# A change to a kernel

A Trainium2 kernel in raw Bass. Each change is traced through the code before it is run; then its result is given, and at the end why.

## The inputs

From the reference program:

~~~python
kernel_name = 'mk_prb_d1_jaxref_r8_fafdae'
_drawn_inputs = setup_inputs
def setup_inputs(seed: int=0):
    np.random.seed(seed)
    _w = jnp.asarray
    def _L0_attn_setup():
        import jax, jax.numpy as jnp
        import numpy as np
        import math
        FEATURE_DIM = 16
        NUM_HEADS = 16
        HIDDEN = 128
        HEAD_DIM = HIDDEN // NUM_HEADS
        EPS = 1e-12
        IU, JU = np.triu_indices(FEATURE_DIM, 1)
        RD = math.sqrt(FEATURE_DIM)
        RRD = math.sqrt(RD)
        R2 = math.sqrt(2.0)
        def taylor_feature_map(x):
            x2 = x[..., :, None] * x[..., None, :]
            off = x2[..., IU, JU]
            diag = jnp.square(x)
            ones = jnp.ones_like(x[..., :1])
            return jnp.concatenate([ones, x / RRD, diag / (RD * R2), off / RD], axis=-1)
        key = jax.random.key(seed)
        k0, k1, k2, k3, k4 = jax.random.split(key, 5)
        b, t = (2, 64)
        s = 1.0 / math.sqrt(HIDDEN)
        return {'hidden_states': jax.random.normal(k0, (b, t, HIDDEN), jnp.float32), 'Wq': jax.random.normal(k1, (NUM_HEADS * FEATURE_DIM, HIDDEN), jnp.float32) * s, 'Wk': jax.random.normal(k2, (NUM_HEADS * FEATURE_DIM, HIDDEN), jnp.float32) * s, 'Wv': jax.random.normal(k3, (HIDDEN, HIDDEN), jnp.float32) * s, 'Wo': jax.random.normal(k4, (HIDDEN, HIDDEN), jnp.float32) * s}
    _L0_attn_in = _L0_attn_setup()
    def _L0_ffn_setup():
        import jax, jax.numpy as jnp
        import numpy as np
        B, F, D, H, E, K = (4, 256, 128, 256, 8, 2)
        key = jax.random.key(seed)
        ks = jax.random.split(key, 9)
        sc = lambda k, shape, fan_in: jax.random.normal(k, shape, jnp.float32) * fan_in ** (-0.5)
        return {'x': jax.random.normal(ks[0], (B, F, D), jnp.float32), 'rw1': sc(ks[1], (D, D), D), 'rb1': jnp.zeros((D,), jnp.float32), 'rw2': sc(ks[2], (D, E), D), 'rb2': jnp.zeros((E,), jnp.float32), 'ew1': sc(ks[3], (E, D, H), D), 'eb1': jnp.zeros((E, H), jnp.float32), 'ew2': sc(ks[4], (E, H, D), H), 'eb2': jnp.zeros((E, D), jnp.float32)}
    _L0_ffn_in = _L0_ffn_setup()
    _d = {'L0_attn_hidden_states': _L0_attn_in['hidden_states'], 'L0_attn_Wq': _L0_attn_in['Wq'], 'L0_attn_Wk': _L0_attn_in['Wk'], 'L0_attn_Wv': _L0_attn_in['Wv'], 'L0_attn_Wo': _L0_attn_in['Wo'], 'L0_ffn_rw1': _L0_ffn_in['rw1'], 'L0_ffn_rb1': _L0_ffn_in['rb1'], 'L0_ffn_rw2': _L0_ffn_in['rw2'], 'L0_ffn_rb2': _L0_ffn_in['rb2'], 'L0_ffn_ew1': _L0_ffn_in['ew1'], 'L0_ffn_eb1': _L0_ffn_in['eb1'], 'L0_ffn_ew2': _L0_ffn_in['ew2'], 'L0_ffn_eb2': _L0_ffn_in['eb2']}
    _x0 = _d['L0_attn_hidden_states']
    _d['L0_attn_hidden_states'] = jax.random.normal(jax.random.fold_in(jax.random.key(seed), 1), (8, 256, 128), dtype=_x0.dtype)
    del _x0
    return _d
def setup_inputs(seed=0):
    import zlib
    import numpy as np
    out = dict(_drawn_inputs(seed))
    spreads = {'L0_ffn_rb1': (0.0, 0.1),
     'L0_ffn_rb2': (0.0, 0.1),
     'L0_ffn_eb1': (0.0, 0.377),
     'L0_ffn_eb2': (0.0, 0.1)}
    factors = {}
    for name, (base, spread) in spreads.items():
        noise = np.random.default_rng([zlib.crc32(name.encode()), seed]).standard_normal(out[name].shape)
        drawn = base * np.exp(spread * noise) if base else spread * noise
        out[name] = jnp.asarray(drawn.astype(out[name].dtype))
    for name, factor in factors.items():
        out[name] = (out[name] * factor).astype(out[name].dtype)
    return out
~~~

## The kernel

This version passes the check below. Parts that the changes do not touch are left out, as marked.

~~~python
from contextlib import ExitStack
import concourse.bass as bass
from concourse import mybir
F32 = mybir.dt.float32
F32R = mybir.dt.float32r
BF16 = mybir.dt.bfloat16
I32 = mybir.dt.int32
U32 = mybir.dt.uint32
ALU = mybir.AluOpType
ACT = mybir.ActivationFunctionType
P = 128
RD = 4.0
EPS_LN = 1e-5
EPS_DEN = 1e-12
def fused_layer(nc, x, wqT, wkT, wvT, woT, rw1, rb1, rw2, rb2, ew1, eb1, ew2, eb2, out):
    B, TB, D = x.shape
    NT = TB // P
    TILES = B * NT
    FD = 16
    H = wqT.shape[1] // FD
    HD = D // H
    HD1 = HD + 1
    E, _, HID = ew1.shape
    NC = HID // P
    PAIRS = H // 2
    NG = H * FD // P
# ... lines 27 to 30 left out
    SW = TB + P
    VG = 32
# ... lines 33 to 35 left out
    out_v = out.rearrange("b (t p) d -> p (b t) d", p=P)
    parts_d = nc.dram_tensor("parts_scratch", (2, 2 * 3, H * FD, TB), BF16, kind="Internal").ap()
    gate_d = nc.dram_tensor("gate_scratch", (2, E, TB), F32, kind="Internal").ap()
    with ExitStack() as ctx:
        def sb(name, shape, dt=F32):
            return ctx.enter_context(nc.sbuf_tensor(name, shape, dt))
        def bank(name, shape):
            return ctx.enter_context(nc.psum_tensor(name, shape, F32))
        def sem(name):
            return ctx.enter_context(nc.semaphore(name))
        ident = sb("ident", [P, P])
        before = sb("before", [P, TB])
        ones = sb("ones", [1, P])
        iota8 = sb("iota8", [P, E])
        den_row = sb("den_row", [P, 8, VG])
        wq_f = sb("wq_f", [P, H * FD])
        wk_f = sb("wk_f", [P, H * FD])
        wv_f = sb("wv_f", [P, D])
        wo_f = sb("wo_f", [P, D])
        rw1_f = sb("rw1_f", [P, D])
        rw2_f = sb("rw2_f", [P, E])
# ... lines 57 to 63 stand in the diff
        wqk_lo = sb("wqk_lo", [P, 2, H * FD], F32R)
        wv_hi = sb("wv_hi", [P, 8, VG], F32R)
        wv_lo = sb("wv_lo", [P, 8, VG], F32R)
        rw1_hi = sb("rw1_hi", [P, D], F32R)
        rw1_lo = sb("rw1_lo", [P, D], F32R)
        ew1_hi = sb("ew1_hi", [P, E, HID], F32R)
        ew1_lo = sb("ew1_lo", [P, E, HID], F32R)
        ew2_hi = sb("ew2_hi", [P, E * NC, D], F32R)
        ew2_lo = sb("ew2_lo", [P, E * NC, D], F32R)
        x_all = sb("x_all", [P, TILES, D])
# ... lines 74 to 76 left out
        inv_var = sb("inv_var", [P, TILES])
        rstd0 = sb("rstd0", [P, TILES])
# ... lines 79 to 85 stand in the diff
        k_stack = sb("k_stack", [KS, 2, H, TB], BF16)
        v_pad = sb("v_pad", [P, 2, NT, 8, VG])
# ... lines 88 to 104 stand in the diff
        top = sb("top", [P, NT, 8])
        topi = sb("topi", [P, NT, 8], U32)
# ... lines 107 to 116 left out
        ps_o = bank("ps_o", [P, 512])
        ps_y = bank("ps_y", [P, 2, TB])
        ps_t = bank("ps_t", [P, 512])
        ps_q = bank("ps_q", [P, 2, TB])
# ... lines 121 to 130 left out
        ew2_lo_done = sem("ew2_lo_done")
# ... lines 132 to 134 left out
        residual_ready = sem("residual_ready")
# ... lines 136 to 146 left out
        gateT_ready = sem("gateT_ready")
        gate_stored = sem("gate_stored")
# ... lines 149 to 155 stand in the diff
        part_m_done = sem("part_m_done")
        parts_ready = sem("parts_ready")
# ... lines 158 to 160 left out
        square_done = sem("square_done")
        mask_done = sem("mask_done")
# ... lines 163 to 175 stand in the diff
        out_psum = sem("out_psum")
        moe_added = sem("moe_added")
# ... lines 178 to 180 left out
        out_ready = sem("out_ready")
        out_stored = sem("out_stored")
# ... lines 183 to 191 left out
        def wait_used(eng, what, n):
            if not isinstance(n, int) or n > 0:
                eng.wait_ge(what, n)
        block = ctx.enter_context(nc.Block())
        @block.sync
        def _(sp):
            for g in range(4):
                n = TILES // 4
                sp.dma_start(x_all[:, g * n:(g + 1) * n, :], x_v[:, g * n:(g + 1) * n, :]).then_inc(x_in[g], 16)
            sp.dma_start(ew1_f[:, :, :], ew1.rearrange("e d h -> d e h")).then_inc(ew1_in, 16)
            sp.dma_start(ew2_f[:, :, :], ew2.rearrange("e (c p) d -> p (e c) d", p=P)).then_inc(ew2_in, 16)
            def store_parts(b, r):
                wait_used(sp, stack_in, b * (16 * STACK_DMAS))
                for g in range(NG):
                    sp.nop(nofuse=True)
                    sp.wait_ge(parts_ready, b * NG + (g + 1))
                    sp.nop(nofuse=True)
                    sp.dma_start(parts_d[r, :, g * P:(g + 1) * P, :].rearrange("n p t -> p n t"),
                                 parts[:, g, :, :, :].rearrange("p m s t -> p (m s) t")).then_inc(parts_stored, 16)
            def load_stacks(b, r, used):
                sp.wait_ge(parts_stored, (b + 1) * (16 * NG))
                sp.nop(nofuse=True)
                wait_used(sp, s_psum, used)
                sp.nop(nofuse=True)
                for stack, m, slots in ((q_stack, 0, Q_SLOTS), (k_stack, 1, K_SLOTS)):
                    for n, part in enumerate(slots):
                        sp.dma_start(stack[n * FD:(n + 1) * FD, r, :, :],
                                     parts_d[r, 3 * m + part, :, :].rearrange("(h f) t -> f h t", f=FD)
                                     ).then_inc(stack_in, 16)
            def spread_gate(b, r, used):
                sp.wait_ge(gateT_ready, b + 1)
                sp.nop(nofuse=True)
                wait_used(sp, gate_in, b * 16)
                sp.nop(nofuse=True)
# ... lines 226 to 252 stand in the diff
            pool.memset(ident[:, :], 0.0).then_inc(const_step, 1)
            pool.memset(before[:, :], 1.0).then_inc(const_step, 1)
            pool.memset(ones[:, :], 1.0).then_inc(const_step, 1)
            pool.memset(den_row[:, :, :], 0.0).then_inc(const_step, 1)
            pool.wait_ge(const_step, 4)
            pool.affine_select(out=ident[:, :], in_=ident[:, :], compare_op=ALU.not_equal, fill=1.0,
                               base=0, pattern=[[-1, P]], channel_multiplier=1).then_inc(const_step, 1)
            pool.affine_select(out=before[:, 0:P], in_=before[:, 0:P], compare_op=ALU.is_ge, fill=0.0,
                               base=0, pattern=[[1, P]], channel_multiplier=-1).then_inc(const_step, 1)
            pool.memset(den_row[:, :, HD:2 * HD1:HD1], 1.0).then_inc(const_step, 1)
            for w in (wv_hi, wv_lo):
                pool.memset(w[:, :, :].bitcast(F32), 0.0).then_inc(const_step, 1)
            pool.memset(v_b[:, :, :, :, :], 0.0).then_inc(const_step, 1)
            pool.iota(iota8[:, :], pattern=[[1, E]], base=0, channel_multiplier=0,
# ... lines 267 to 292 stand in the diff
                pool.wait_ge(ew2_hi_done, e + 1)
# ... lines 294 to 325 stand in the diff
            def split_hi(e):
                act.activation(ew1_hi[:, e, :], ew1_f[:, e, :], ACT.Copy).then_inc(ew1_hi_done, 1)
                act.activation(ew2_hi[:, NC * e:NC * (e + 1), :], ew2_f[:, NC * e:NC * (e + 1), :],
                               ACT.Copy).then_inc(ew2_hi_done, 1)
            def xT(b, r):
                act.wait_ge(xT_psum, b + 1)
                act.activation(xT_hi[:, r, :], ps_t[:, 0:TB], ACT.Copy).then_inc(xT_hi_done, 1)
            def part_h(b, g):
                act.wait_ge(q_psum, b * NG + (g + 1))
# ... lines 335 to 340 stand in the diff
            def tanh(b):
                act.wait_ge(route_step, b * ROUTE_STEPS + 7)
# ... lines 343 to 361 stand in the diff
                if k % HALF == 0:
                    wait_used(act, pv_done, b * 2 - 1 + k // HALF)
                act.activation(w_att[:, k, :, :], ps_s[:, :, 0:SW], ACT.Square, bias=1.0,
# ... lines 365 to 371 stand in the diff
                last.then_inc(silu_done, 1)
            def leave(b):
# ... lines 374 to 382 stand in the diff
                act.activation(yT[:, :], ps_q[:, 0, :], ACT.Copy).then_inc(yT_ready, 1)
# ... lines 384 to 405 stand in the diff
            for g in range(4):
                dve.wait_ge(x_in[g], 16)
                for t in range(g * TILES // 4, (g + 1) * TILES // 4):
                    last = dve.bn_stats(stats[:, t, :], x_all[:, t, :])
            last.then_inc(ln_step, 1)
            dve.wait_ge(ln_step, 1)
            for t in range(TILES):
                last = dve.bn_aggr(mv[:, t, :], stats[:, t, :])
            last.then_inc(den_step, 1)
            dve.wait_ge(den_step, 1)
            dve.tensor_scalar(var_eps[:, :], mv[:, :, 1], EPS_LN, None, ALU.add).then_inc(ln_step, 1)
# ... lines 417 to 419 left out
            dve.tensor_tensor(newton[:, :], rstd0[:, :], rstd0[:, :], ALU.mult).then_inc(ln_step, 1)
            dve.wait_ge(ln_step, 4)
            dve.tensor_tensor(newton[:, :], newton[:, :], var_eps[:, :], ALU.mult).then_inc(ln_step, 1)
            dve.wait_ge(ln_step, 5)
            dve.tensor_scalar(newton[:, :], newton[:, :], -0.5, 1.5, ALU.mult, ALU.add).then_inc(ln_step, 1)
            dve.wait_ge(ln_step, 6)
            dve.tensor_tensor(rstd[:, :], rstd0[:, :], newton[:, :], ALU.mult).then_inc(ln_step, 1)
            dve.wait_ge(ln_step, 7)
            def normalise(b, r):
                for t in range(NT):
                    dve.tensor_scalar(xn[:, r, t, :], x_all[:, bass.ds(b * NT + t, 1), :].squeeze(1),
                                      mv[:, bass.ds(b * NT + t, 1), 0:1].squeeze(1),
                                      rstd[:, bass.ds(b * NT + t, 1)],
                                      ALU.subtract, ALU.mult).then_inc(xn_ready, 1)
# ... lines 434 to 444 left out
            for hi, lo, w in pairs:
                dve.tensor_tensor(lo, w, hi.bitcast(F32), ALU.subtract).then_inc(w_split, 1)
            def xT(b, r):
                dve.wait_ge(xT_hi_done, b + 1)
                dve.tensor_tensor(xT_lo[:, r, :], ps_t[:, 0:TB], xT_hi[:, r, :].bitcast(F32),
# ... lines 450 to 457 stand in the diff
                    dve.wait_ge(route_step, b * ROUTE_STEPS + n)
                dve.wait_ge(lg_psum, b + 1)
                dve.tensor_copy(lg[:, :, :].rearrange("p t e -> p (t e)"), ps_t[:, 0:NT * E]).then_inc(lg_read, 1)
                dve.wait_ge(lg_read, b + 1)
                dve.nop(nofuse=True)
# ... lines 463 to 475 left out
            def route_weigh(b, r):
                dve.wait_ge(tanh_done, b + 1)
                dve.tensor_scalar(w12[:, :, 0], th[:, :], 0.5, 0.5, ALU.mult, ALU.add)
                dve.tensor_scalar(w12[:, :, 1], th[:, :], -0.5, 0.5, ALU.mult, ALU.add).then_inc(route_step, 1)
                dve.wait_ge(route_step, b * ROUTE_STEPS + 8)
                dve.tensor_tensor(hotw[:, :, :, :].rearrange("p t j e -> p (t j) e"),
                                  hot[:, :, :, :].rearrange("p t j e -> p (t j) e"),
                                  w12[:, :, :].rearrange("p t j -> p (t j)").unsqueeze(2).to_broadcast([P, NT * 2, E]),
                                  ALU.mult).then_inc(route_step, 1)
                dve.wait_ge(route_step, b * ROUTE_STEPS + 9)
                dve.tensor_tensor(gate[:, r, :, :], hotw[:, :, 0, :], hotw[:, :, 1, :],
# ... lines 487 to 516 stand in the diff
                    "p g (i d) -> p g i d", d=HD1)
                dve.tensor_scalar(den[:, :, :], num[:, :, :, HD], 2 * EPS_DEN, None, ALU.add).then_inc(den_step, 1)
                dve.wait_ge(den_step, b * 2 + 2)
                dve.reciprocal(rden[:, :, :], den[:, :, :]).then_inc(den_step, 1)
                dve.wait_ge(den_step, b * 2 + 3)
# ... lines 522 to 567 stand in the diff
                pe.matmul(dst, lhs[0], rhs[0], start=start, stop=False, **kw)
                pe.matmul(dst, lhs[0], rhs[1], start=False, stop=False, **kw)
# ... lines 570 to 578 stand in the diff
            def r1(b, r):
                pe.wait_ge(xT_lo_done, b + 1)
                mm3(ps_t[:, 0:TB], (rw1_hi[:, :], rw1_lo[:, :]), xT_of(r)).then_inc(r1_psum, 1)
            def logits(b, r):
                pe.wait_ge(r1_ready, b + 1)
                for t in range(NT):
                    pe.matmul(ps_t[:, t * E:(t + 1) * E], r1T[:, r, t * P:(t + 1) * P], rw2_f[:, :],
                              start=True, stop=False)
                    last = pe.matmul(ps_t[:, t * E:(t + 1) * E], ones[0:1, :], rb2_r[:, :], start=False, stop=True)
                last.then_inc(lg_psum, 1)
            def v(b, r):
                pe.wait_ge(lg_read, b + 1)
                w = [s[:, :, :].rearrange("p g c -> p (g c)") for s in (wv_hi, wv_lo)]
                for t in range(NT):
                    last = mm3(ps_t[:, t * TB:(t + 1) * TB], xT_of(r, slice(t * P, (t + 1) * P)), w)
                last.then_inc(v_psum, 1)
            def gate_T(b, r):
                pe.wait_ge(v_ready, b + 1)
                pe.wait_ge(gate_ready, b + 1)
                for t in range(NT):
# ... lines 599 to 607 stand in the diff
                    last = mm3(ps_q[:, m, :], w, xT_of(r))
                last.then_inc(q_psum, 1)
            def scores(b, r, k):
                wait_used(pe, square_done, b * PAIRS + k)
                for j in range(2):
                    h = 2 * k + j
                    pe.matmul(ps_s[:, j, 0:TB], k_stack[:, r, h, 0:P], q_stack[:, r, h, :], start=True, stop=True)
                    last = pe.matmul(ps_s[:, j, TB:SW], k_stack[:, r, h, P:TB], q_stack[:, r, h, P:TB],
                                     start=True, stop=True)
                last.then_inc(s_psum, 1)
            def prefix_v(b, r):
                wait_used(pe, yn_ready, b)
                for a in range(2):
                    va = [v_pad[:, r, t, 4 * a:4 * (a + 1), :].rearrange("p g c -> p (g c)") for t in range(NT)]
                    pe.matmul(ps_y[:, a, :], va[0], before[:, :], start=(a == 0), stop=False, skip_group_check=True)
# ... lines 623 to 630 stand in the diff
                            k = HALF * half + g
                            if j == 0:
                                w = v_pad[:, r, t, k, 0:HD1]
                            else:
                                w = v_b[:, r, t, k, :]
                            dst = ps_y[VG * g:VG * g + HD1 * (j + 1), half, t * P:TB]
                            last = pe.matmul(dst, w, w_att[:, k, j, cols], start=False,
                                             stop=(half == 1 and j == 1 and t == 1), skip_group_check=True)
                last.then_inc(pv_done, 1)
            def hidden(b, r, e):
                wait_used(pe, silu_done, b * E + max(e - 1, 0))
                for c in range(NC):
# ... lines 643 to 659 stand in the diff
                pe.wait_ge(rest_done, b_groups(b))
                for t in range(NT):
                    for a in range(2):
                        last = pe.transpose(ps_q[:, t, a * P:(a + 1) * P], yn[:, a, t * P:(t + 1) * P], ident[:, :])
# ... lines 664 to 675 stand in the diff
                for t in range(NT):
                    last = pe.transpose(ps_q[:, 0, t * P:(t + 1) * P], y[:, t, :], ident[:, :])
                last.then_inc(yT_psum, 1)
            def attention_out(b):
                pe.wait_ge(yT_ready, b + 1)
                for t in range(NT):
                    last = pe.matmul(ps_q[:, 0, t * D:(t + 1) * D], yT[:, t * P:(t + 1) * P], wo_f[:, :],
# ... lines 683 to 689 stand in the diff
            logits(0, 0)
            for g in range(NG):
                qk(0, 0, g)
            v(0, 0)
            gate_T(0, 0)
            def batch(b, r, has_last, has_next):
# ... lines 696 to 743 stand in the diff
    import concourse.bacc as bacc
    from concourse.bass_utils import run_bass_kernel_spmd
    g = {k: np.asarray(v) for k, v in inputs.items()}
    A, M = "L0_attn_", "L0_ffn_"
    E, _, HID = g[M + "ew1"].shape
    laid = {
        "x": g[A + "hidden_states"],
        "wqT": g[A + "Wq"].T, "wkT": g[A + "Wk"].T, "wvT": g[A + "Wv"].T, "woT": g[A + "Wo"].T,
        "rw1": g[M + "rw1"], "rb1": g[M + "rb1"].reshape(-1, 1),
# ... lines 753 to 759 stand in the diff
    for name, a in laid.items():
# ... lines 761 to 766 left out
~~~

## The check

Each version is built for the chip and then run in the instruction-level simulator with its race detector on. The run must end, and the outputs must be finite and agree with the reference within bounds. A version can fail by a data race, a semaphore race, a deadlock, NaN or inf, wrong values, a read of memory that it has not written, or a refusal by the build. The simulator fills memory that was never written with NaN and refuses most reads of bytes that still belong to an earlier tile.

## Change 1, to the kernel above

~~~diff
--- before.py
+++ after.py
@@ -57,7 +57,7 @@
         rb1_c = sb("rb1_c", [P, 1])
         rb2_r = sb("rb2_r", [1, E])
         eb1_c = sb("eb1_c", [P, E * NC])
-        eb2_r = sb("eb2_r", [E, D])
+        eb2_c = sb("eb2_c", [P, E])
         ew1_f = sb("ew1_f", [P, E, HID])
         ew2_f = sb("ew2_f", [P, E * NC, D])
         wqk_hi = sb("wqk_hi", [P, 2, H * FD], F32R)
@@ -79,7 +79,6 @@
         newton = sb("newton", [P, TILES])
         rstd = sb("rstd", [P, TILES])
         xn = sb("xn", [P, 2, NT, D])
-        acc = sb("acc", [P, 2, NT, D])
         xT_hi = sb("xT_hi", [P, 2, TB], F32R)
         xT_lo = sb("xT_lo", [P, 2, TB], F32R)
         q_stack = sb("q_stack", [KS, 2, H, TB], BF16)
@@ -88,17 +87,17 @@
         v_b = sb("v_b", [P, 2, NT, 8, 2 * HD1])
         r1T = sb("r1T", [P, 2, TB])
         gate = sb("gate", [P, 2, NT, E])
+        oT = sb("oT", [P, 2, TB])
         gate_b = sb("gate_b", [P, 2, E, TB])
         parts = sb("parts", [P, NG, 2, 3, TB], BF16)
-        rest = sb("rest", [P, 2, TB])
+        rest = sb("rest", [P, NG, 2, TB])
         gateT = sb("gateT", [E, TB])
         w_att = sb("w_att", [P, PAIRS, 2, SW])
         yn = sb("yn", [P, 2, TB])
         y = sb("y", [P, NT, D])
         yT = sb("yT", [P, TB])
-        oT = sb("oT", [P, TB])
         h_f = sb("h_f", [P, 2, NC, TB])
-        h_g = sb("h_g", [P, 2, NC, TB])
+        weighed = sb("weighed", [P, 2, TB])
         h_hi = sb("h_hi", [P, 2, NC, TB], F32R)
         h_lo = sb("h_lo", [P, 2, NC, TB], F32R)
         lg = sb("lg", [P, NT, E])
@@ -149,7 +148,6 @@
         gate_in = sem("gate_in")
         v_psum = sem("v_psum")
         v_ready = sem("v_ready")
-        v_b_ready = sem("v_b_ready")
         q_psum = sem("q_psum")
         part_h_done = sem("part_h_done")
         rest_done = sem("rest_done")
@@ -163,13 +161,12 @@
         pv_done = sem("pv_done")
         h_psum = sem("h_psum")
         silu_done = sem("silu_done")
-        h_g_done = sem("h_g_done")
         h_hi_done = sem("h_hi_done")
         h_lo_done = sem("h_lo_done")
-        eb2_done = sem("eb2_done")
         o_psum = sem("o_psum")
+        o_weighed = sem("o_weighed")
+        o_added = sem("o_added")
         yn_ready = sem("yn_ready")
-        oT_ready = sem("oT_ready")
         num_psum = sem("num_psum")
         den_step = sem("den_step")
         y_ready = sem("y_ready")
@@ -226,27 +223,27 @@
                 sp.dma_start(gate_d[r, :, :], gateT[:, :]).then_inc(gate_stored, 16)
                 sp.wait_ge(gate_stored, (b + 1) * 16)
                 sp.nop(nofuse=True)
-                wait_used(sp, h_g_done, used)
+                wait_used(sp, o_weighed, used)
                 sp.nop(nofuse=True)
                 sp.dma_start(gate_b[:, r, :, :].rearrange("p e t -> p (e t)"),
                              gate_d[r:r + 1, :, :].rearrange("o e t -> o (e t)").to_broadcast([P, E * TB])
                              ).then_inc(gate_in, 16)
-            def store(b, r):
+            def store(b):
                 sp.wait_ge(out_ready, b + 1)
                 sp.nop(nofuse=True)
-                sp.dma_start(out_v[:, bass.ds(b * NT, NT), :], acc[:, r, :, :]).then_inc(out_stored, 16)
+                sp.dma_start(out_v[:, bass.ds(b * NT, NT), :], x_all[:, bass.ds(b * NT, NT), :]).then_inc(out_stored, 16)
             store_parts(0, 0)
             load_stacks(0, 0, 0)
             spread_gate(0, 0, 0)
             def batch(b, r, has_last, has_next):
-                if has_last:
-                    store(b - 1, 1 - r)
                 if has_next:
                     store_parts(b + 1, 1 - r)
                     load_stacks(b + 1, 1 - r, b * PAIRS)
                     spread_gate(b + 1, 1 - r, b * E)
+                if has_last:
+                    store(b - 1)
             for_batches(sp, batch)
-            store(B - 1, 1)
+            store(B - 1)
             sp.wait_ge(out_stored, 16 * B)
         @block.gpsimd
         def _(pool):
@@ -267,26 +264,13 @@
                       allow_small_or_imprecise_dtypes=True).then_inc(const_step, 1)
             def residual(b, r):
                 pool.wait_ge(xn_ready, NT * (b + 1))
-                pool.tensor_tensor(acc[:, r, :, :], x_all[:, bass.ds(b * NT, NT), :], xn[:, r, :, :],
-                                   ALU.add).then_inc(residual_ready, 1)
-            def parts_ml(b, g):
-                pool.wait_ge(rest_done, b * NG + (g + 1))
-                pool.nop(nofuse=True)
-                pool.tensor_copy(parts[:, g, :, 1, :], rest[:, :, :]).then_inc(part_m_done, 1)
+                pool.tensor_tensor(x_all[:, bass.ds(b * NT, NT), :], x_all[:, bass.ds(b * NT, NT), :],
+                                   xn[:, r, :, :], ALU.add).then_inc(residual_ready, 1)
+            def part_l(b, g):
                 pool.wait_ge(part_m_done, b * NG + (g + 1))
-                pool.tensor_tensor(parts[:, g, :, 2, :], rest[:, :, :], parts[:, g, :, 1, :],
+                pool.tensor_tensor(parts[:, g, :, 2, :], rest[:, g, :, :], parts[:, g, :, 1, :],
                                    ALU.subtract).then_inc(parts_ready, 1)
-            def spread_v(b, r):
-                pool.wait_ge(v_ready, b + 1)
-                pool.nop(nofuse=True)
-                pool.tensor_copy(v_b[:, r, :, :, HD1:2 * HD1].rearrange("p t g d -> p (t g) d"),
-                                 v_pad[:, r, :, :, HD1:2 * HD1].rearrange("p t g d -> p (t g) d")
-                                 ).then_inc(v_b_ready, 1)
-            residual(0, 0)
-            for g in range(NG):
-                parts_ml(0, g)
-            spread_v(0, 0)
-            for e in range(E):
+            def low_weights(e):
                 pool.wait_ge(ew1_hi_done, e + 1)
                 pool.tensor_tensor(ew1_lo[:, e, :], ew1_f[:, e, :], ew1_hi[:, e, :].bitcast(F32),
                                    ALU.subtract).then_inc(ew1_lo_done, 1)
@@ -294,32 +278,44 @@
                 pool.tensor_tensor(ew2_lo[:, NC * e:NC * (e + 1), :], ew2_f[:, NC * e:NC * (e + 1), :],
                                    ew2_hi[:, NC * e:NC * (e + 1), :].bitcast(F32),
                                    ALU.subtract).then_inc(ew2_lo_done, 1)
+            def mask(b, k):
+                pool.wait_ge(square_done, b * PAIRS + (k + 1))
+                pool.nop(nofuse=True)
+                for j in range(2):
+                    diag = w_att[:, k, j, :].rearrange("p (n q) -> p n q", q=P)[:, 0:3:2, :]
+                    last = pool.affine_select(out=diag, in_=diag, compare_op=ALU.is_ge, fill=0.0, base=0,
+                                              pattern=[[0, 2], [1, P]], channel_multiplier=-1)
+                last.then_inc(mask_done, 1)
+            def add_expert(b, r, e):
+                pool.wait_ge(o_weighed, b * E + (e + 1))
+                if e > 1:
+                    pool.wait_ge(o_added, b * (E - 1) + (e - 1))
+                pool.tensor_tensor(oT[:, r, :], oT[:, r, :], weighed[:, e % 2, :], ALU.add).then_inc(o_added, 1)
+            for g in range(NG):
+                part_l(0, g)
+            low_weights(0)
+            low_weights(1)
             def batch(b, r, has_last, has_next):
                 for k in range(PAIRS):
-                    if has_next:
-                        if k in (4, 5):
-                            parts_ml(b + 1, k - 4)
-                        if k == 6:
-                            spread_v(b + 1, 1 - r)
-                            wait_used(pool, out_stored, b * 16)
-                            residual(b + 1, 1 - r)
-                    pool.wait_ge(square_done, b * PAIRS + (k + 1))
-                    pool.nop(nofuse=True)
-                    for j in range(2):
-                        diag = w_att[:, k, j, :].rearrange("p (n q) -> p n q", q=P)[:, 0:3:2, :]
-                        last = pool.affine_select(out=diag, in_=diag, compare_op=ALU.is_ge, fill=0.0, base=0,
-                                                  pattern=[[0, 2], [1, P]], channel_multiplier=-1)
-                    last.then_inc(mask_done, 1)
-                    pool.wait_ge(h_g_done, b * E + (k + 1))
-                    wait_used(pool, o_psum, b * E + max(k - 1, 0))
-                    pool.nop(nofuse=True)
-                    pool.tensor_copy(h_hi[:, k % 2, :, :], h_g[:, k % 2, :, :]).then_inc(h_hi_done, 1)
+                    mask(b, k)
+                    if k >= 3:
+                        add_expert(b, r, k - 2)
+                    elif has_last and k < 2:
+                        add_expert(b - 1, 1 - r, E - 2 + k)
+                    if has_next and k in (2, 3):
+                        part_l(b + 1, k - 2)
+                    if k == 5:
+                        residual(b, r)
+                    if not has_last and k + 2 < E:
+                        low_weights(k + 2)
             for_batches(pool, batch)
+            add_expert(B - 1, 1, E - 2)
+            add_expert(B - 1, 1, E - 1)
         @block.scalar
         def _(act):
             for dst, src in ((wq_f, wqT), (wk_f, wkT), (wv_f, wvT), (rw1_f, rw1)):
                 act.dma_start(dst[:, :], src).then_inc(wqkvr_in, 16)
-            for dst, src in ((rb1_c, rb1), (rw2_f, rw2), (rb2_r, rb2), (eb1_c, eb1), (wo_f, woT), (eb2_r, eb2)):
+            for dst, src in ((rb1_c, rb1), (rw2_f, rw2), (rb2_r, rb2), (eb1_c, eb1), (wo_f, woT), (eb2_c, eb2)):
                 act.dma_start(dst[:, :], src).then_inc(small_in, 16)
             act.wait_ge(ln_step, 3)
             act.activation(rstd0[:, :], inv_var[:, :], ACT.Sqrt).then_inc(sqrt_done, 1)
@@ -335,6 +331,9 @@
                 if g == 0:
                     wait_used(act, parts_stored, b * (16 * NG))
                 act.activation(parts[:, g, :, 0, :], ps_q[:, :, :], ACT.Copy).then_inc(part_h_done, 1)
+            def part_m(b, g):
+                act.wait_ge(rest_done, b * NG + (g + 1))
+                act.activation(parts[:, g, :, 1, :], rest[:, g, :, :], ACT.Copy).then_inc(part_m_done, 1)
             def r1(b, r):
                 act.wait_ge(r1_psum, b + 1)
                 act.activation(r1T[:, r, :], ps_t[:, 0:TB], ACT.Silu, bias=rb1_c[:, 0:1]).then_inc(r1_ready, 1)
@@ -343,19 +342,20 @@
                 act.activation(th[:, :], gap[:, :], ACT.Tanh, scale=0.5).then_inc(tanh_done, 1)
             def gate_T(b):
                 act.wait_ge(gateT_psum, b + 1)
-                wait_used(act, eb2_done, b)
                 wait_used(act, gate_stored, b * 16)
                 act.activation(gateT[:, :], ps_t[0:E, 0:TB], ACT.Copy).then_inc(gateT_ready, 1)
             act.wait_ge(small_in, 16 * SMALL_DMAS)
             xT(0, 0)
             r1(0, 0)
-            tanh(0)
             for g in range(NG):
                 part_h(0, g)
-            gate_T(0)
+                part_m(0, g)
+            tanh(0)
             act.wait_ge(ew1_in, 16)
             act.wait_ge(ew2_in, 16)
-            for e in range(E):
+            split_hi(0)
+            gate_T(0)
+            for e in range(1, E):
                 split_hi(e)
             def square(b, k):
                 act.wait_ge(s_psum, b * PAIRS + (k + 1))
@@ -365,7 +365,7 @@
                                scale=1.0 / RD).then_inc(square_done, 1)
             def silu(b, e):
                 act.wait_ge(h_psum, b * E + (e + 1))
-                wait_used(act, h_g_done, b * E + max(e - 1, 0))
+                wait_used(act, h_lo_done, b * E + max(e - 1, 0))
                 for c in range(NC):
                     last = act.activation(h_f[:, e % 2, c, :], ps_h[:, e % 2, c * TB:(c + 1) * TB], ACT.Silu,
                                           bias=eb1_c[:, e * NC + c:e * NC + c + 1])
@@ -374,9 +374,6 @@
                 act.wait_ge(pv_done, b * 2 + 2)
                 wait_used(act, num_psum, b)
                 act.activation(yn[:, :, :], ps_y[:, :, :], ACT.Copy).then_inc(yn_ready, 1)
-                act.wait_ge(o_psum, b * E + E)
-                wait_used(act, out_psum, b)
-                act.activation(oT[:, :], ps_o[:, 0:TB], ACT.Copy).then_inc(oT_ready, 1)
             def y_T(b):
                 act.wait_ge(yT_psum, b + 1)
                 wait_used(act, att_psum, b)
@@ -384,22 +381,27 @@
             def batch(b, r, has_last, has_next):
                 for k in range(PAIRS):
                     square(b, k)
-                    if has_last and k == 1:
-                        y_T(b - 1)
+                    silu(b, k)
                     if has_next:
+                        if k == 0:
+                            xT(b + 1, 1 - r)
                         if k == 1:
-                            xT(b + 1, 1 - r)
-                        if k == 2:
                             r1(b + 1, 1 - r)
-                        if k == 4:
+                        if k in (1, 2):
+                            part_h(b + 1, k - 1)
+                        if k in (2, 3):
+                            part_m(b + 1, k - 2)
+                        if k == 3:
                             tanh(b + 1)
-                        if k in (3, 4):
-                            part_h(b + 1, k - 3)
-                        if k == 6:
+                        if k == 5:
                             gate_T(b + 1)
-                    silu(b, k)
-                leave(b)
+                    if has_last:
+                        if k == 1:
+                            leave(b - 1)
+                        if k == 5:
+                            y_T(b - 1)
             for_batches(act, batch)
+            leave(B - 1)
             y_T(B - 1)
         @block.vector
         def _(dve):
@@ -450,8 +452,8 @@
                                   ALU.subtract).then_inc(xT_lo_done, 1)
             def qk_rest(b, g):
                 dve.wait_ge(part_h_done, b * NG + (g + 1))
-                wait_used(dve, parts_ready, b * NG + g)
-                dve.tensor_tensor(rest[:, :, :], ps_q[:, :, :], parts[:, g, :, 0, :],
+                wait_used(dve, parts_ready, (b - 1) * NG + (g + 1))
+                dve.tensor_tensor(rest[:, g, :, :], ps_q[:, :, :], parts[:, g, :, 0, :],
                                   ALU.subtract).then_inc(rest_done, 1)
             def route_choose(b):
                 def step(n):
@@ -487,30 +489,40 @@
                                   ALU.add).then_inc(gate_ready, 1)
             def v(b, r):
                 dve.wait_ge(v_psum, b + 1)
+                dve.tensor_tensor(v_b[:, r, :, :, HD1:2 * HD1].rearrange("p t g d -> p (t g) d"),
+                                  ps_t[:, :].rearrange("p (n c) -> p n c", c=VG)[:, :, HD1:2 * HD1],
+                                  den_row[:, 0:1, HD1:2 * HD1].to_broadcast([P, NT * 8, HD1]), ALU.add)
                 dve.tensor_tensor(v_pad[:, r, :, :, :].rearrange("p t g c -> p t (g c)"),
                                   ps_t[:, :].rearrange("p (t c) -> p t c", t=NT),
                                   den_row[:, :, :].rearrange("p g c -> p (g c)").unsqueeze(1).to_broadcast([P, NT, 8 * VG]),
                                   ALU.add).then_inc(v_ready, 1)
             xT(0, 0)
             dve.wait_ge(const_step, 11)
+            for g in range(NG):
+                qk_rest(0, g)
             route_choose(0)
             route_weigh(0, 0)
-            for g in range(NG):
-                qk_rest(0, g)
             v(0, 0)
-            def split_h(b, r, e):
+            def split_h(b, e):
                 dve.wait_ge(silu_done, b * E + (e + 1))
+                wait_used(dve, o_psum, b * E + max(e - 1, 0))
+                dve.tensor_copy(h_hi[:, e % 2, :, :], h_f[:, e % 2, :, :]).then_inc(h_hi_done, 1)
+                dve.wait_ge(h_hi_done, b * E + (e + 1))
+                dve.tensor_tensor(h_lo[:, e % 2, :, :], h_f[:, e % 2, :, :], h_hi[:, e % 2, :, :].bitcast(F32),
+                                  ALU.subtract).then_inc(h_lo_done, 1)
+            def weigh(b, r, e):
                 if e == 0:
                     dve.wait_ge(gate_in, (b + 1) * 16)
-                wait_used(dve, h_hi_done, b * E + max(e - 1, 0))
-                dve.tensor_tensor(h_g[:, e % 2, :, :], h_f[:, e % 2, :, :],
-                                  gate_b[:, r, e, :].unsqueeze(1).to_broadcast([P, NC, TB]),
-                                  ALU.mult).then_inc(h_g_done, 1)
-            def low_h(b, e):
-                dve.wait_ge(h_hi_done, b * E + (e + 1))
-                wait_used(dve, o_psum, b * E + max(e - 1, 0))
-                dve.tensor_tensor(h_lo[:, e % 2, :, :], h_g[:, e % 2, :, :], h_hi[:, e % 2, :, :].bitcast(F32),
-                                  ALU.subtract).then_inc(h_lo_done, 1)
+                    dst = oT[:, r, :]
+                else:
+                    dst = weighed[:, e % 2, :]
+                    if e > 2:
+                        dve.wait_ge(o_added, b * (E - 1) + (e - 2))
+                    else:
+                        wait_used(dve, o_added, b * (E - 1))
+                dve.wait_ge(o_psum, b * E + (e + 1))
+                dve.scalar_tensor_tensor(out=dst, in0=ps_o[:, 0:TB], scalar=eb2_c[:, e:e + 1],
+                                         in1=gate_b[:, r, e, :], op0=ALU.add, op1=ALU.mult).then_inc(o_weighed, 1)
             def divide(b):
                 dve.wait_ge(num_psum, b + 1)
                 num = ps_q[:, :, :].rearrange("p t (g c) -> p (t g) c", c=VG)[:, :, 0:2 * HD1].rearrange(
@@ -522,46 +534,53 @@
                 dve.tensor_tensor(y[:, :, :].rearrange("p t (g i d) -> p (t g) i d", i=2, d=HD), num[:, :, :, 0:HD],
                                   rden[:, :, :].unsqueeze(3).to_broadcast([P, VROWS * 2, 2, HD]),
                                   ALU.mult).then_inc(y_ready, 1)
-            def add_experts(b, r):
+            def add_experts(b):
                 dve.wait_ge(out_psum, b + 1)
                 dve.wait_ge(residual_ready, b + 1)
-                dve.tensor_tensor(acc[:, r, :, :], ps_t[:, 0:TB].rearrange("p (t d) -> p t d", d=D),
-                                  acc[:, r, :, :], ALU.add).then_inc(moe_added, 1)
-            def add_attention(b, r):
+                res = x_all[:, bass.ds(b * NT, NT), :]
+                dve.tensor_tensor(res, ps_t[:, 0:TB].rearrange("p (t d) -> p t d", d=D), res, ALU.add).then_inc(moe_added, 1)
+            def add_attention(b):
                 dve.wait_ge(att_psum, b + 1)
                 dve.wait_ge(moe_added, b + 1)
-                dve.tensor_tensor(acc[:, r, :, :], ps_q[:, 0, :].rearrange("p (t d) -> p t d", d=D),
-                                  acc[:, r, :, :], ALU.add).then_inc(out_ready, 1)
+                res = x_all[:, bass.ds(b * NT, NT), :]
+                dve.tensor_tensor(res, ps_q[:, 0, :].rearrange("p (t d) -> p t d", d=D), res, ALU.add).then_inc(out_ready, 1)
             def batch(b, r, has_last, has_next):
                 for k in range(PAIRS):
                     if has_next and k == 0:
                         wait_used(dve, residual_ready, b)
                         wait_used(dve, xT_psum, b)
                         normalise(b + 1, 1 - r)
-                    if has_last:
+                    if k > 0:
+                        split_h(b, k - 1)
+                    elif has_last:
+                        split_h(b - 1, E - 1)
+                    if k > 1:
+                        weigh(b, r, k - 2)
+                    elif has_last:
+                        weigh(b - 1, 1 - r, E - 2 + k)
+                    if has_next:
                         if k == 0:
-                            divide(b - 1)
-                            add_experts(b - 1, 1 - r)
-                        if k == 2:
-                            add_attention(b - 1, 1 - r)
-                    if has_next:
-                        if k == 1:
                             xT(b + 1, 1 - r)
+                        if k in (1, 2):
+                            qk_rest(b + 1, k - 1)
                         if k == 3:
                             route_choose(b + 1)
-                        if k in (3, 4):
-                            qk_rest(b + 1, k - 3)
                         if k == 4:
                             route_weigh(b + 1, 1 - r)
                             v(b + 1, 1 - r)
-                    split_h(b, r, k)
-                    if k >= 1:
-                        low_h(b, k - 1)
-                low_h(b, E - 1)
+                    if has_last:
+                        if k == 4:
+                            divide(b - 1)
+                        if k == 7:
+                            add_experts(b - 1)
+                            add_attention(b - 1)
             for_batches(dve, batch)
+            split_h(B - 1, E - 1)
+            weigh(B - 1, 1, E - 2)
             divide(B - 1)
-            add_experts(B - 1, 1)
-            add_attention(B - 1, 1)
+            weigh(B - 1, 1, E - 1)
+            add_experts(B - 1)
+            add_attention(B - 1)
         @block.tensor
         def _(pe):
             def mm3(dst, lhs, rhs, start=True, stop=True, **kw):
@@ -570,9 +589,9 @@
                 return pe.matmul(dst, lhs[1], rhs[0], start=False, stop=stop, **kw)
             def xT_of(r, cols=slice(0, TB)):
                 return xT_hi[:, r, cols], xT_lo[:, r, cols]
-            def xT(b, r, used):
+            def xT(b, r):
                 pe.wait_ge(xn_ready, NT * (b + 1))
-                wait_used(pe, moe_added, used)
+                wait_used(pe, gateT_ready, b)
                 for t in range(NT):
                     last = pe.transpose(ps_t[:, t * P:(t + 1) * P], xn[:, r, t, :], ident[:, :])
                 last.then_inc(xT_psum, 1)
@@ -599,9 +618,7 @@
                     last = pe.transpose(ps_t[0:E, t * P:(t + 1) * P], gate[:, r, t, :], ident[:, :])
                 last.then_inc(gateT_psum, 1)
             def qk(b, r, g):
-                if g == 0:
-                    wait_used(pe, out_ready, b - 1)
-                else:
+                if g > 0:
                     pe.wait_ge(rest_done, b * NG + g)
                 for m in range(2):
                     w = [s[:, m, g * P:(g + 1) * P] for s in (wqk_hi, wqk_lo)]
@@ -623,8 +640,6 @@
                     pe.matmul(ps_y[:, a, P:TB], va[1], before[:, 0:P], start=False, stop=False, skip_group_check=True)
             def weigh_v(b, r, half):
                 pe.wait_ge(mask_done, b * PAIRS + HALF * (half + 1))
-                if half == 0:
-                    pe.wait_ge(v_b_ready, b + 1)
                 for j in range(2):
                     for t, cols in ((0, slice(0, TB)), (1, slice(TB, SW))):
                         for g in range(HALF):
@@ -643,17 +658,13 @@
                     w = [s[:, e, c * P:(c + 1) * P] for s in (ew1_hi, ew1_lo)]
                     last = mm3(ps_h[:, e % 2, c * TB:(c + 1) * TB], w, xT_of(r))
                 last.then_inc(h_psum, 1)
-            def output_bias(b):
-                wait_used(pe, oT_ready, b)
-                pe.wait_ge(gateT_ready, b + 1)
-                pe.matmul(ps_o[:, 0:TB], eb2_r[:, :], gateT[:, :], start=True, stop=False,
-                          skip_group_check=True).then_inc(eb2_done, 1)
             def expert_out(b, e):
                 pe.wait_ge(h_lo_done, b * E + (e + 1))
+                wait_used(pe, o_weighed, b * E + e)
                 for c in range(NC):
                     w = [s[:, e * NC + c, :] for s in (ew2_hi, ew2_lo)]
-                    last = mm3(ps_o[:, 0:TB], w, (h_hi[:, e % 2, c, :], h_lo[:, e % 2, c, :]), start=False,
-                               stop=(e == E - 1 and c == NC - 1), skip_group_check=True)
+                    last = mm3(ps_o[:, 0:TB], w, (h_hi[:, e % 2, c, :], h_lo[:, e % 2, c, :]),
+                               start=(c == 0), stop=(c == NC - 1))
                 last.then_inc(o_psum, 1)
             def num_T(b):
                 pe.wait_ge(yn_ready, b + 1)
@@ -664,12 +675,12 @@
                 last.then_inc(num_psum, 1)
             def b_groups(b):
                 return min(NG * (b + 2), NG * B) if isinstance(b, int) else NG * (b + 2)
-            def out_T(b, last_batch):
-                pe.wait_ge(oT_ready, b + 1)
+            def out_T(b, r, last_batch):
+                pe.wait_ge(o_added, (b + 1) * (E - 1))
                 if not last_batch:
                     pe.wait_ge(gateT_ready, b + 2)
                 for t in range(NT):
-                    last = pe.transpose(ps_t[:, t * P:(t + 1) * P], oT[:, t * P:(t + 1) * P], ident[:, :])
+                    last = pe.transpose(ps_t[:, t * P:(t + 1) * P], oT[:, r, t * P:(t + 1) * P], ident[:, :])
                 last.then_inc(out_psum, 1)
             def y_T(b):
                 pe.wait_ge(y_ready, b + 1)
@@ -683,7 +694,7 @@
                                      start=True, stop=True)
                 last.then_inc(att_psum, 1)
             pe.wait_ge(const_step, 11)
-            xT(0, 0, 0)
+            xT(0, 0)
             pe.wait_ge(w_split, 10)
             r1(0, 0)
             pe.wait_ge(small_in, 16 * SMALL_DMAS)
@@ -696,48 +707,49 @@
                 pe.wait_ge(stack_in, (b + 1) * (16 * STACK_DMAS))
                 for k in range(PAIRS):
                     scores(b, r, k)
-                    if has_last:
-                        if k == 0:
-                            num_T(b - 1)
-                            out_T(b - 1, False)
-                        if k == 1:
-                            y_T(b - 1)
-                        if k == 2:
-                            attention_out(b - 1)
-                    if k == 0:
-                        prefix_v(b, r)
-                    if has_next:
-                        if k == 1:
-                            xT(b + 1, 1 - r, b)
-                        if k == 2:
-                            r1(b + 1, 1 - r)
-                        if k == 3:
-                            logits(b + 1, 1 - r)
-                        if k in (3, 4):
-                            qk(b + 1, 1 - r, k - 3)
-                        if k == 4:
-                            v(b + 1, 1 - r)
-                        if k == 6:
-                            gate_T(b + 1, 1 - r)
-                    if isinstance(b, int) and b == 0:
+                    if k > 1:
+                        if not has_last:
+                            pe.wait_ge(ew2_lo_done, k - 1)
+                        expert_out(b, k - 2)
+                    elif has_last:
+                        expert_out(b - 1, E - 2 + k)
+                    if not has_last:
                         pe.wait_ge(ew1_lo_done, k + 1)
                     hidden(b, r, k)
-                    if k == 5:
+                    if has_last:
+                        if k == 1:
+                            weigh_v(b - 1, 1 - r, 1)
+                        if k == 3:
+                            num_T(b - 1)
+                        if k == 5:
+                            y_T(b - 1)
+                    if k == 3:
+                        prefix_v(b, r)
+                    if k == 4:
                         weigh_v(b, r, 0)
-                    if k == 0:
-                        output_bias(b)
-                    else:
-                        if isinstance(b, int) and b == 0:
-                            pe.wait_ge(ew2_lo_done, k)
-                        expert_out(b, k - 1)
-                if isinstance(b, int) and b == 0:
-                    pe.wait_ge(ew2_lo_done, E)
-                expert_out(b, E - 1)
-                weigh_v(b, r, 1)
+                    if has_next:
+                        if k == 0:
+                            xT(b + 1, 1 - r)
+                        if k == 1:
+                            r1(b + 1, 1 - r)
+                        if k in (1, 2):
+                            qk(b + 1, 1 - r, k - 1)
+                        if k == 2:
+                            logits(b + 1, 1 - r)
+                        if k == 3:
+                            v(b + 1, 1 - r)
+                        if k == 5:
+                            gate_T(b + 1, 1 - r)
+                    if has_last and k == 6:
+                        out_T(b - 1, 1 - r, not has_next)
+                        attention_out(b - 1)
             for_batches(pe, batch)
+            expert_out(B - 1, E - 2)
+            weigh_v(B - 1, 1, 1)
+            expert_out(B - 1, E - 1)
             num_T(B - 1)
-            out_T(B - 1, True)
             y_T(B - 1)
+            out_T(B - 1, 1, True)
             attention_out(B - 1)
 def kernel(**inputs):
     import numpy as np
@@ -753,7 +765,7 @@
         "rw2": g[M + "rw2"], "rb2": g[M + "rb2"].reshape(1, -1),
         "ew1": g[M + "ew1"],
         "eb1": g[M + "eb1"].reshape(E * (HID // P), P).T,
-        "ew2": g[M + "ew2"], "eb2": g[M + "eb2"],
+        "ew2": g[M + "ew2"], "eb2": g[M + "eb2"].T,
     }
     nc = bacc.Bacc("TRN2", target_bir_lowering=False, num_devices=1)
     arrays, args = {}, []
~~~

### Trace

1. The hunks, in order.
- Buffers: `eb2_r` becomes `eb2_c [P, E]`. `acc` and `h_g` go. `oT` gains two slots, `rest` gains an NG axis, and `weighed [P, 2, TB]` is new.
- Semaphores: `v_b_ready`, `h_g_done`, `eb2_done` and `oT_ready` go. `o_weighed` and `o_added` come.
- SP: `spread_gate` waits on `o_weighed`. The store reads `x_all` and comes after the loads.
- Pool: residual in place in `x_all`, `part_l`, `low_weights` interleaved, `mask`, `add_expert`.
- ACT: `part_m` added, `oT` copy removed from `leave`, steps moved.
- DVE: `v` writes `v_b`. `split_h` makes hi and lo. `weigh` reads `ps_o` with bias and gate. The final adds move to k = 7.
- PE: new waits in `xT`, `expert_out` and `out_T`. `num_T` moves to k = 3, `y_T` to 5, `out_T` and `attention_out` to 6.
- Host: `eb2` is transposed.

2. Space. Per partition, `acc` frees 2048 B, `h_g` 4096, old `oT` 1024 and `eb2_r` 512. Added are 2048 for `rest`, 2048 for `oT`, 2048 for `weighed` and 32 for `eb2_c`. The net is 1504 B less, so space closes.

3. New operands. `scalar_tensor_tensor` in `weigh` has in0 in PSUM (`ps_o`), in1 in SBUF and a [P, 1] pointer scalar. That is one tensor input from PSUM, which the Trainium skill's page "PSUM — Partial Sum Buffer" allows for VectorE. `eb2_c` is read after `o_psum`, and PE passed `small_in` before any `expert_out`, so its bytes are there. The Pool adds touch only SBUF.

4. Does the expert chain close? `expert_out(b, e)` waits `o_weighed >= 8b + e`, so `ps_o` is drained before `start=(c == 0)`. `weigh(b, r, e)` for e = 3 waits `o_added >= 7b + 1`, which is `add_expert` 1, the last reader of `weighed[1]`. For e = 7 it waits 7b + 5, `add_expert` 5. `out_T(b-1)` waits `o_added >= 7b`, all seven adds of batch b-1. The chain closes.

5. Low weights. Are `expert_out(0, 6)` and `(0, 7)` in batch 1 free of an `ew2_lo` wait? PE waited `ew1_lo_done >= 8` at k = 7 of batch 0, and Pool issued `ew2_lo` 6 before it. For 7, `o_weighed >= 7` implies `weigh(0, ., 6)`, which waited `o_added >= 4`. Pool issues `add_expert(0, ., 4)` after `low_weights(7)`, so the last is ordered as well.

6. A cycle? In iteration b, PE k = 0 does `expert_out(b-1, 6)`, which needs `split_h(6)` from DVE k = 7 of b-1. DVE k = 7 needs `o_psum` for expert 5 from PE k = 7, and `out_psum` from PE k = 6. At k = 1, `expert_out(b-1, 7)` needs `split_h(7)` and `weigh(6)`, both DVE k = 0. At k = 3, PE `v` needs `lg_read`. DVE reaches it after `weigh(b, r, 1)`, fed by `expert_out(b, 1)` earlier at PE k = 3. No cycle is visible.

7. `ps_t` and `ps_q` at the turn of an iteration. `xT(b+2)` writes `ps_t` after `out_T(b-1)`. It waits `xn_ready` from `normalise(b+2)`, which DVE issues after `add_attention(b-1)`. That waits `moe_added >= b`, so `add_experts` has finished. `qk(b+2, ., 0)` has no wait of its own now, but `r1(b+2)` just before it waits `xT_lo_done >= b + 3`, a DVE instruction behind `add_attention(b-1)` on a strict FIFO engine. Both close.

8. `ps_q` inside iteration b, first with `has_last` and `has_next` at b = 1. PE issues `qk(2, 0, 0)` at k = 1, `qk(2, 0, 1)` at k = 2 and `num_T(0)` at k = 3. The second `qk` output has two readers: ACT `part_h(2, 1)` and DVE `qk_rest(2, 1)`, both at k = 2. `num_T` overwrites the whole of `ps_q` with transposes. Its guard is `pe.wait_ge(rest_done, b_groups(b))`, with `return min(NG * (b + 2), NG * B)`. For argument 0 that is 4. `rest_done` reaches 2 for batch 0, 4 for batch 1 and 6 for batch 2. PE already passed `rest_done >= 5` inside `qk(2, 0, 1)`, so the value 4 adds nothing. Value 6 is what covers the second group. In the old order `num_T(0)` stood at k = 0, before `qk(2, ...)`, and 4 was right there.

9. Does another wait supply that edge? Between `qk(2, 0, 1)` and `num_T(0)` PE passes these:
- `logits(2)` waits `r1_ready`, from ACT k = 1.
- `scores(1, r, 3)` waits `square_done >= 11`, which is `square(1, 2)`. ACT issues that before `silu(1, 2)` and `part_h(2, 1)`.
- `expert_out(1, 1)` waits `h_lo_done >= 10` and `o_weighed >= 9`, which are `split_h(1, 1)` and `weigh(1, r, 0)`. DVE issues both before `qk_rest(2, 1)` at k = 2.
- `hidden(1, r, 3)` waits `silu_done >= 10`, which is `silu(1, 1)`.
- `yn_ready >= 1` comes from `leave(0)` at ACT k = 1.
None is behind `part_h(2, 1)` or `qk_rest(2, 1)`. The transposes may write `ps_q` while ACT or DVE reads it. This is an unordered write against reads of the same bytes. The PSUM page adds that two engines on one bank and quadrant at once raise a collision.

10. `ps_t` has the same pattern. At b = 1, PE runs `gate_T(2, 0)` at k = 5 and `out_T(0, 0, False)` at k = 6. ACT reads `ps_t` in `gate_T(2)` and then raises `gateT_ready` to 3. `out_T(0)` waits `pe.wait_ge(gateT_ready, b + 2)`, which is 2 and was met by batch 1. The other waits at k = 6 up to the transposes of `out_T` are `square_done >= 14` (`square(1, 5)`, ahead of ACT `gate_T(2)`), experts up to 4, `silu_done >= 13`, and `o_added >= 7`, the adds of batch 0. `attention_out` does wait on `yT_ready`, but only after `out_T`. So `out_T(0)` is unordered with the ACT read of the gate transpose too.

11. Other moved pieces. `v_b` and `v_pad` of slot 1-r are rewritten after `v_psum`, issued on PE behind `weigh_v(b-1, 1-r, 1)`. `gate_b[1-r]` is rewritten after `o_weighed >= 8b`. `rest[g]` is rewritten after `parts_ready` of the previous batch. These close. The body of `for_batches` is left out, but the indices `b - 1` and `b + 1` fix the relations above in any middle batch.

12. Weighing. Batch 0 shows no fault. In the first middle batch `num_T(b-1)` can overwrite `ps_q` before group 1 of batch b+1 has been read, since its wait lags by one batch. `out_T(b-1)` repeats this on `ps_t` later in the same iteration. Wrong query or key parts could follow, but a race detector should meet the missing edge first, at `num_T` against `part_h` or `qk_rest`. The forecast is a data race.

Verdict before the run: it fails with a data race (chance of passing: 4 in 100).

### Result

The version failed with a data race.

~~~text
PsumBankConflict: PSUM bank conflict (core 0): PE WRITE(ps_q) and the earlier Activation READ(ps_q) both use PSUM bank 7, partitions 0-31, and nothing orders them: the earlier instruction is Activation instruction #81 and engine PE is only synchronized with Activation instructions through #78.
Prior Instruction I-849 : ACT Activation wait:S[q_psum]>=R[Activation_tmp_846] out=[dt.bfloat16@parts_set+1536:[[3072, 128], [768, 2], [1, 256]]] in=[dt.float32@ps_q_set:[[512, 128], [1, 512]], 0, 1, 0] func=ActivationFunctionType.Copy  update:S[part_h_done]++1
Current Instruction I-2221 :  PE Matmult wait:S[rest_done]>=R[PE_tmp_2181] out=[dt.float32@ps_q_set:[[512, 128], [1, 128]]] in=[dt.float32@ident_set:[[128, 128], [1, 128]], dt.float32@yn_set:[[512, 128], [1, 128]]] start_tensor_calc=True stop_tensor_calc=True is_transpose=True tile_size=(128, 128) tile_position=(0, 0) 
~~~

## Trying a fix

Steps 8 and 9 found this: the transposes of `num_T` (I-2221) wait on a `rest_done` count one batch old, while `part_h` (I-849) reads `ps_q`. Step 10 names the same slip in `out_T`, on `gateT_ready` and `ps_t`. Each bound needs one more batch.

~~~diff
--- before.py
+++ after.py
@@ -675,9 +675,9 @@
                 last.then_inc(num_psum, 1)
             def b_groups(b):
-                return min(NG * (b + 2), NG * B) if isinstance(b, int) else NG * (b + 2)
+                return min(NG * (b + 3), NG * B) if isinstance(b, int) else NG * (b + 3)
             def out_T(b, r, last_batch):
                 pe.wait_ge(o_added, (b + 1) * (E - 1))
                 if not last_batch:
-                    pe.wait_ge(gateT_ready, b + 2)
+                    pe.wait_ge(gateT_ready, b + 3)
                 for t in range(NT):
                     last = pe.transpose(ps_t[:, t * P:(t + 1) * P], oT[:, r, t * P:(t + 1) * P], ident[:, :])
~~~

`rest_done` rises after the DVE read, which itself waited for `part_h_done`, so both readers are covered. Both new counts come from work placed earlier: DVE k = 2 feeds PE k = 3, and ACT k = 5 feeds PE k = 6. The `min` bounds the tail at 16, and the last batch skips the gate wait. The main risks are a symbolic last batch in the left-out `for_batches`, which would deadlock, and a fault that the first one hid. A pass is likely. Chance of passing: 85 in 100.

The patched version passed the check.

The run confirms that both raised waits together pass the check; the patched version was not run on a chip. It cures the `ps_q` fault, since each bound now asks for the last reader and no more. The `out_T` hunk was not tested alone and rests on the code. It gives up only the unsafe overlap of `num_T` and `out_T` with those readers; the move to k = 3 and k = 6 stays. The printed lines show no other place to mend.

## Why change 1 failed

The deciding rule is the bank rule: a TensorE write and a ScalarE read of one bank and quadrant need an order between them. The message applies it, and the PSUM skill page gives it. Before the change, `num_T` and `out_T` ran at k = 0, ahead of the next batch's `qk` and `gate_T`, so the lower counts were enough.

On the chip such an overlap raises `PSUM_COLLISION` and spoils the read, and an early overwrite loses q and k values. The result could be wrong there too; that was not run.

The trace in hindsight. Step 8 decided it, with 4 asked, 5 already met and 6 needed, and step 9 ruled out the other waits. The DVE `qk_rest` read that the trace also named is not in the message. Step 10's second fault holds by the code: at b = 1 the wait asks for 2 where 3 is needed. No run shows it alone, and the patched version mends it in the same try. Steps 11 and 12 rested partly on the unprinted body of `for_batches`, and step 11 said so. The pass supports the closures of steps 4 to 7 in the simulator only.

To carry over. When a step that reuses a PSUM bank is moved later across the next batch's writes to that bank, recompute its wait count: unless another wait already gives that order, the count must cover the last read of the newest data placed there. A threshold already met earlier on the same queue adds no new order while its semaphore only rises.
